# A change to a kernel

A Trainium2 kernel in raw Bass. Each change is traced through the code before it is run; then its result is given, and at the end why.

## The inputs

From the reference program:

~~~python
kernel_name = 'mk_perceiver_d2_seqx_r4_0c5ecc'
~~~

The reference program's inputs, by name, type and shape:

~~~text
x: float32 [16, 64, 256]
ctx_768: float32 [16, 1601, 192]
L0_xattn_wq: float32 [256, 256]
L0_xattn_bq: float32 [256]
L0_xattn_wk: float32 [192, 256]
L0_xattn_bk: float32 [256]
L0_xattn_wv: float32 [192, 256]
L0_xattn_bv: float32 [256]
L0_xattn_wo: float32 [256, 256]
L0_xattn_bo: float32 [256]
L0_attn_norm_w: float32 [256]
L0_attn_Wq: float32 [256, 1024]
L0_attn_Wkv: float32 [256, 1024]
L0_attn_Wout: float32 [512, 256]
L0_attn_q_gamma: float32 [16, 64]
L0_attn_k_gamma: float32 [8, 64]
L0_ffn_w1: float32 [256, 1024]
L0_ffn_b1: float32 [1024]
L0_ffn_w2: float32 [1024, 256]
L0_ffn_b2: float32 [256]
L1_xattn_Wq: float32 [256, 512]
L1_xattn_Wk: float32 [192, 512]
L1_xattn_Wv: float32 [192, 512]
L1_xattn_Wo: float32 [512, 256]
L1_xattn_bo: float32 [256]
L1_attn_t_k: float32 [256, 256]
L1_attn_t_v: float32 [256, 256]
L1_attn_t_q: float32 [256, 256]
L1_attn_W1: float32 [64, 256]
L1_attn_b1: float32 [64]
L1_attn_W2: float32 [256, 64]
L1_attn_b2: float32 [256]
L1_ffn_ln_gamma: float32 [256]
L1_ffn_ln_beta: float32 [256]
L1_ffn_router_w: float32 [8, 256]
L1_ffn_gate_up_w: float32 [8, 1536, 256]
L1_ffn_down_w: float32 [8, 256, 768]
L1_ffn_shared_gate_up_w: float32 [512, 256]
L1_ffn_shared_down_w: float32 [256, 256]
~~~

## The kernel

This version passes the check below. Parts that the changes do not touch are left out, as marked.

~~~python
from contextlib import ExitStack
import concourse.bass as bass
from concourse import mybir
F32 = mybir.dt.float32
F32R = mybir.dt.float32r
I32 = mybir.dt.int32
U32 = mybir.dt.uint32
ALU = mybir.AluOpType
ACT = mybir.ActivationFunctionType
AX = mybir.AxisListType
NB, NQ, D, DC, NK = 16, 64, 256, 192, 1601
NT = 8
KT = 13
# ... lines 14 to 18 left out
    def at(self, event=None, by=1):
        self.n += by
        if event is not None:
            self.value[event] = self.n
        return self.h
# ... lines 24 to 28 left out
    def then_inc(self, sem, by):
        return self
class Counting:
    def wait_ge(self, sem, value):
        return None
# ... lines 34 to 43 left out
    def wait_ge(self, sem, value):
        if value > 0 and self.met.get(id(sem), 0) < value:
            self.met[id(sem)] = value
            self.e.wait_ge(sem, value)
class Carve:
    def __init__(self, t, off=0):
        self.t, self.off = t, off
    def __call__(self, parts, *shape):
        n = 1
        for s in shape:
            n *= s
        v = self.t[0:parts, self.off:self.off + n]
        self.off += n
        if len(shape) == 2:
            v = v.rearrange("p (a b) -> p a b", b=shape[1])
        elif len(shape) == 3:
            v = v.rearrange("p (a b c) -> p a b c", b=shape[1], c=shape[2])
        assert self.off <= self.t.shape[1], (self.off, self.t.shape)
        return v
def flat(v):
    return v.rearrange("p a b -> p (a b)")
def mm(e, out, pairs, first=True, last=True):
    n = len(pairs)
    for i, (a, b) in enumerate(pairs):
        m = e.matmul(out, a, b, start=(first and i == 0), stop=(last and i == n - 1))
    return m
class Chip:
    def __init__(self, nc, d, out, ctx):
        self.nc, self.d, self.out, self.ctx, self.signals = nc, d, out, ctx, []
        self.ps = ctx.enter_context(nc.psum_tensor("ps", [128, 8, 512], F32))
# ... lines 74 to 76 left out
        self.hT = self.sb("hT", [128, 2, NT * 128])
        self.ident = self.sb("ident", [128, 128])
# ... lines 79 to 89 left out
        self.half = cc(128, 1)
# ... lines 91 to 97 left out
        self.dv, self.ac, self.po = self.sig("dve_own"), self.sig("act_own"), self.sig("pool_own")
        self.var, self.root, self.normed = self.sig("var"), self.sig("root"), self.sig("normed")
        self.hT_turned, self.hT_act, self.hT_dve = self.sig("hT_turned"), self.sig("hT_act"), self.sig("hT_dve")
        self.biased, self.x_new = self.sig("biased"), self.sig("x_new")
# ... lines 102 to 106 left out
        self.summed, self.o_out, self.o_norm, self.o_turned = self.sig("summed"), self.sig("o_out"), self.sig("o_norm"), self.sig("o_turned")
        self.projected, self.a_out = self.sig("projected"), self.sig("a_out")
        self.q_made, self.q_hi, self.q_out, self.q_diag = self.sig("q_made"), self.sig("q_hi"), self.sig("q_out"), self.sig("q_diag")
    def sb(self, name, shape, dt=F32):
        return self.ctx.enter_context(self.nc.sbuf_tensor(name, shape, dt))
# ... lines 112 to 114 left out
    def turn(self, e, out, v, k=128):
        return e.transpose(out, v, self.ident[0:k, 0:k])
def moments(c, e, w, tag, t):
    e.bn_stats(c.st[:, t, :], c.x[:, t, :]).then_inc(c.dv.at(), 1)
    w.wait_ge(*c.dv.now())
    e.bn_aggr(c.mv[:, t, :], c.st[:, t, :]).then_inc(c.dv.at(("moments", tag, t)), 1)
def root_pool(c, e, w, tag, t):
    ve, rs, s = c.ve[:, t:t + 1], c.rs[:, t:t + 1], c.ss2[:, t:t + 1]
    w.wait_ge(*c.dv(("moments", tag, t)))
    e.tensor_scalar(ve, c.mv[:, t, 1:2], 1e-5, None, ALU.add).then_inc(c.po.at(), 1)
    w.wait_ge(*c.po.now())
    w.wait_ge(*c.po("half"))
    e.tensor_tensor(rs, ve, c.half, ALU.pow).then_inc(c.po.at(), 1)
    w.wait_ge(*c.po.now())
    e.tensor_tensor(s, ve, rs, ALU.mult).then_inc(c.po.at(), 1)
    w.wait_ge(*c.po.now())
    e.tensor_tensor(s, s, rs, ALU.mult).then_inc(c.po.at(), 1)
    w.wait_ge(*c.po.now())
    e.tensor_scalar(s, s, -0.5, 1.5, ALU.mult, ALU.add).then_inc(c.po.at(), 1)
    w.wait_ge(*c.po.now())
    e.tensor_tensor(rs, rs, s, ALU.mult).then_inc(c.po.at(("rooted", tag, t)), 1)
    w.wait_ge(*c.po.now())
def norm_tile(c, e, w, tag, t):
    w.wait_ge(*c.po(("rooted", tag, t)))
    e.tensor_scalar(c.h[:, t, :], c.x[:, t, :], c.mv[:, t, 0:1], c.rs[:, t:t + 1],
                    ALU.subtract, ALU.mult).then_inc(c.normed.at((tag, t)), 1)
def norm_dve(c, e, w, tag, rms=False):
# ... lines 142 to 160 left out
def norm_act(c, e, w, tag, rms=False):
    w.wait_ge(*c.var(tag))
    e.activation(c.sd, c.ve, ACT.Sqrt).then_inc(c.root.at(tag), 1)
    if rms:
        w.wait_ge(*c.var((tag, "rms")))
        e.activation(c.sd, c.ve, ACT.Sqrt).then_inc(c.root.at((tag, "rms")), 1)
def turn_h_pe(c, e, w, tag, taken):
    n = 0
    for half in range(2):
        for k in range(2):
            w.wait_ge(*c.normed((tag, 4 * half + 3)))
            w.wait_ge(*c.in_const("small"))
            if n >= 2:
                w.wait_ge(*taken((tag, n - 2)))
            for i in range(4):
                m = c.turn(e, c.ps[:, n % 2, 128 * i:128 * i + 128], c.h[:, 4 * half + i, 128 * k:128 * k + 128])
            m.then_inc(c.hT_turned.at((tag, n)), 1)
            n += 1
def take_h_act(c, e, w, tag):
    for n in range(4):
        half, k = n // 2, n % 2
        w.wait_ge(*c.hT_turned((tag, n)))
        e.copy(c.hT[:, k, 512 * half:512 * half + 512], c.ps[:, n % 2, :]).then_inc(c.hT_act.at((tag, n)), 1)
def latents(c, first):
    nc, d, ps, hT = c.nc, c.d, c.ps, c.hT
    arena0, arenaR0 = first
    ar, arr = Carve(arena0), Carve(arenaR0)
# ... lines 188 to 193 left out
    V = [ar(128, KT, 256) for _ in range(2)]
# ... lines 195 to 204 left out
    N = 2 * NB
# ... lines 206 to 221 left out
    def turns(r):
        return (r + 1) // 2 if r % 2 and 0 <= (r + 1) // 2 < N else None
    def asks(r):
        return (r + 5) // 8 if (r + 5) % 8 == 0 and 1 <= (r + 5) // 8 < NT else None
    def projects(r):
        return NT - 1 if r == LAST else (r - 9) // 8 if r >= 9 and r % 8 == 1 else None
    bank = {}
    def at(*use):
        if use not in bank:
            bank[use] = len(bank) % 8
        return bank[use]
# ... lines 233 to 266 left out
    def sp(e, w):
# ... lines 268 to 290 left out
    def pe(e, w):
        emptied = {}
        def take(*use):
            b = at(*use)
            if b in emptied:
                w.wait_ge(*emptied[b])
            return b
# ... lines 298 to 664 left out
    def ended(w):
        w.wait_ge(*c.projected((x0, NT - 1)))
        w.wait_ge(*c.dv(("moments", x0, NT - 1)))
        w.wait_ge(*c.exp_a((x0, N - 1, 3, 3)))
        w.wait_ge(*added_p((N - 1, 3)))
# ... lines 670 to 673 left out
def selfattn(c, m, ended):
    d, ps, psf, hT = c.d, c.ps, c.psf, c.hT
# ... lines 676 to 678 left out
    ar, ah = Carve(m.sa), Carve(flat(c.h[:, :, :]))
# ... lines 680 to 686 left out
    at = Carve(m.sat)
# ... lines 688 to 696 left out
    def bank(t, i):
# ... lines 698 to 700 left out
    def sp(e, w):
        ended(w)
        e.dma_start(caus, d["causal"]).then_inc(in_caus.at("in", 16), 16)
# ... lines 704 to 799 left out
    def dve(e, w):
# ... lines 801 to 805 left out
        def project(t):
            w.wait_ge(*qkv(t))
            src = psf[:, 512 * bank(t, 0):512 * bank(t, 0) + 1536].rearrange("p (a c) -> p a c", c=64)
# ... lines 809 to 811 left out
        def norms(half):
            u = slice(4 * half, 4 * half + 4)
            w.wait_ge(*roots(half))
            e.tensor_scalar(s2[:, u, :], s2[:, u, :], 1e-12, None, ALU.max).then_inc(c.dv.at(), 1)
            w.wait_ge(*c.dv.now())
            e.reciprocal(s3[:, u, :], s2[:, u, :]).then_inc(inv.at(half), 1)
# ... lines 818 to 852 left out
        norm_dve(c, e, w, sa, rms=True)
        for half in range(2):
# ... lines 855 to 877 left out
    def act(e, w):
# ... lines 879 to 883 left out
        def project(t):
            src = psf[:, 512 * bank(t, 0):512 * bank(t, 0) + 1536].rearrange("p (a c) -> p a c", c=64)
# ... lines 886 to 891 left out
        def norms(half):
            u = slice(4 * half, 4 * half + 4)
            w.wait_ge(*sq_sum(4 * half + 3))
            e.activation(s2[:, u, :], s1[:, u, :], ACT.Sqrt).then_inc(roots.at(half), 1)
# ... lines 896 to 916 left out
        norm_act(c, e, w, sa, rms=True)
        for i, j in ((0, 1), (1, 0), (1, 1)):
            split_w(i, j)
        for half in range(2):
# ... lines 921 to 956 left out
    def over(w):
# ... lines 958 to 962 left out
def ffn(c, m, ended, then):
    d, ps = c.d, c.ps
# ... lines 965 to 970 left out
    ff = "ff"
    w_hi, w_lo = c.w_hi, c.w_lo
    up, gelu, g_hi, g_lo, down = c.sig("up"), c.sig("gelu"), c.sig("g_hi"), c.sig("g_lo"), c.sig("down")
    def sp(e, w):
        ended(w)
        for k in ("wq", "wk", "wv", "wo"):
            e.dma_start(m.X1[k], d["x1_" + k]).then_inc(c.in_x1.at(k, 16), 16)
        e.dma_start(c.biasb[:, :], d["f_b2"].partition_broadcast(128)).then_inc(c.in_bias[1].at("in", 16), 16)
        then.sp(e, w)
    def pe(e, w):
        ended(w)
        turn_h_pe(c, e, w, ff, c.hT_dve)
        for n in range(16):
            half, f = n // 8, n % 8
            u, o, bank = slice(512 * half, 512 * half + 512), slice(128 * f, 128 * f + 128), 2 + n % 4
# ... lines 986 to 991 left out
        for t in range(NT):
            bank, o = 6 + t % 2, slice(128 * t, 128 * t + 128)
# ... lines 994 to 1020 left out
    def act(e, w):
        ended(w)
        w.wait_ge(*c.in_ff("f_w2"))
        e.copy(w1h, m.fw1).then_inc(w_hi.at("w1"), 1)
        e.copy(w2h, m.fw2).then_inc(w_hi.at("w2"), 1)
        norm_act(c, e, w, ff)
        for n in range(4):
            half, k = n // 2, n % 2
            w.wait_ge(*c.hT_turned((ff, n)))
            e.copy(hTh[:, k, 512 * half:512 * half + 512], ps[:, n % 2, :]).then_inc(c.hT_act.at((ff, n)), 1)
        for n in range(16):
            half, f = n // 8, n % 8
            w.wait_ge(*up(n))
            if n >= 2:
                w.wait_ge(*g_lo(n - 2))
            e.activation(gs[n % 2], ps[:, 2 + n % 4, :], ACT.Gelu, bias=c.b1c[:, f:f + 1]).then_inc(gelu.at(n), 1)
            w.wait_ge(*gelu(n))
            e.copy(gTh[:, f, 512 * half:512 * half + 512], gs[n % 2]).then_inc(g_hi.at(n), 1)
        then.act(e, w)
    def pool(e, w):
        ended(w)
        for k, v, hi, lo in (("w1", m.fw1, w1h, w1l), ("w2", m.fw2, w2h, w2l)):
            w.wait_ge(*w_hi(k))
            e.tensor_tensor(lo, v, hi, ALU.subtract).then_inc(w_lo.at(k), 1)
        w.wait_ge(*c.in_bias[1]("in"))
        w.wait_ge(*c.normed((ff, NT - 1)))
        e.tensor_tensor(c.x[:, :, :], c.x[:, :, :], c.biasb[:, :].unsqueeze(1).broadcast_to([128, NT, D]),
                        ALU.add).then_inc(c.biased.at(ff), 1)
        for t in range(NT):
            then.pool(e, w, t)
    def split(w):
        w.wait_ge(*w_lo("w2"))
# ... lines 1053 to 1059 stand in the diff
    NP = H // 2
    NH = hpg * 64
    aw, ar, arr = Carve(m.wsb), Carve(m.arena), Carve(m.arenaR)
# ... lines 1063 to 1068 stand in the diff
    aT = ar(128, G, 128)
    mx4, mx = [ar(128, 4) for _ in range(2)], [ar(128, 1) for _ in range(2)]
    rc = [ar(128, 1) for _ in range(2)]
    c1h, c1l, c2 = [[arr(128, NK + 1)] for _ in range(3)]
    qh, ql = [arr(128, 2, H * 64) for _ in range(2)]
    for v in (c1h, c1l, c2):
# ... lines 1075 to 1081 stand in the diff
    absorbed, qa_hi, qa_lo = c.sig("absorbed"), c.sig("qa_hi"), c.sig("qa_lo")
    o_take, va_made = c.sig("o_take"), c.sig("va_made")
    def raw1(b):
        return rawB if b else P
# ... lines 1086 to 1094 left out
    def projects(n):
        m = n - 3
        return m // NP // 2 if m >= 0 and m % NP == NP - 1 and m // NP % 2 == 1 else None
    def asks(n):
# ... lines 1099 to 1105 stand in the diff
            w.wait_ge(*c.split_lo((x1, b - 1, 3)))
# ... lines 1107 to 1110 left out
    def load_cn(e, w, b):
        if b:
            w.wait_ge(*cn_made((b - 1, 3)))
# ... lines 1114 to 1116 left out
        e.dma_start(rawn[0:KL, 12, :], d["ctx"][b, 1536:NK, :]).then_inc(in_cn.at(b, 16), 16)
    def sp_ahead(e, w):
        sa_ended(w)
# ... lines 1120 to 1132 stand in the diff
                   [(W["wq"][:, k, 128 * g:128 * g + 128], hT[:, k, 128 * tile:128 * tile + 128]) for k in range(2)])
        p.then_inc(c.q_made.at((x1, tile)), 1)
    def absorb_pe(e, w, b, g):
        qs = flat(qbd[b % 2][:, g * hpg:(g + 1) * hpg, :])
        w.wait_ge(*c.q_diag((x1, b)))
        w.wait_ge(*c.in_x1("wo"))
# ... lines 1139 to 1152 stand in the diff
            for g in range(G):
                absorb_pe(e, w, 0, g)
# ... lines 1155 to 1164 stand in the diff
            bank7[0] = c.q_out((x1, tile))
        def absorb(b, g):
            w.wait_ge(*bank7[0])
            absorb_pe(e, w, b, g)
            bank7[0] = qa_lo((b, g))
        def turn_p(n, g):
            bank = 4 + g % 2
            w.wait_ge(*c.exp_b((x1, n)))
            w.wait_ge(*taken[bank])
# ... lines 1174 to 1178 left out
        def scores(n, i):
# ... lines 1180 to 1182 left out
            q, k = slice(128 * j, 128 * j + 128), slice(400 * i, 400 * i + u)
# ... lines 1184 to 1190 stand in the diff
            w.wait_ge(*c2_lo((b, i)))
# ... lines 1192 to 1197 left out
        def values(n, part):
            o, v = ps[:, 6, 0:386], cN[n // NP % 2]
            if part == 0:
                w.wait_ge(*c.p_lo((x1, n, 3)))
                w.wait_ge(*(c.o_norm((x1, n - 1)) if n else c.x_new(("ff", NT - 2))))
                w.wait_ge(*cn_made((n // NP, 3)))
# ... lines 1204 to 1211 left out
        def turn(n):
            w.wait_ge(*c.o_norm((x1, n)))
            w.wait_ge(*bank7[0])
            c.turn(e, ps[:, 7, 0:128], On[n % 2][:, 0:128])
            c.turn(e, ps[:, 7, 128:256], On[n % 2][:, 64:192]).then_inc(c.o_turned.at((x1, n)), 1)
            bank7[0] = o_take(n)
# ... lines 1218 to 1223 left out
        def project(tile):
            w.wait_ge(*c.a_out((x1, tile, G - 1)))
            w.wait_ge(*bank7[0])
            mm(e, ps[:, 7, 0:256], [(aT[:, g, :], W["wo"][:, g, :]) for g in range(G)]).then_inc(c.projected.at((x1, tile)), 1)
            bank7[0] = c.x_new((x1, tile))
        for n in range(N + 2):
# ... lines 1230 to 1234 left out
            if 1 <= n <= N:
                turn_p(n - 1, 0)
                turn_p(n - 1, 1)
# ... lines 1238 to 1243 stand in the diff
            if n < N:
                scores(n, 2)
# ... lines 1246 to 1263 stand in the diff
        w.wait_ge(*c.split_hi((x1, b, i)))
        e.tensor_tensor(c2[a][64:128, k], raw2[64:128, k], c2[a][64:128, k], ALU.subtract).then_inc(c2_lo.at((b, i)), 1)
    def queries_dve(e, w, tile):
# ... lines 1267 to 1269 left out
        e.tensor_copy(qT[tile % 2], ps[:, q_bank(tile), 0:128 * G].rearrange("p (g n) -> p g n", n=128)).then_inc(c.q_out.at((x1, tile)), 1)
    def absorb_dve(e, w, b, g):
        k = slice(g * NH, (g + 1) * NH)
        w.wait_ge(*qa_hi((b, g)))
        e.tensor_tensor(ql[:, :, k], ps[:, a_bank(b, g), 0:2 * NH].rearrange("p (a c) -> p a c", c=NH), qh[:, :, k],
                        ALU.subtract).then_inc(qa_lo.at((b, g)), 1)
# ... lines 1276 to 1278 left out
    def dve_ahead(e, w, t):
        if t == 0:
            up_ended(w)
            context_pads(e, 0)
        else:
            norm_tile(c, e, w, into, t - 1)
        if t in (1, 2, 4, 5):
            split_low(e, w, 0, (1, 2, 4, 5).index(t))
        if t == 3:
            queries_dve(e, w, 0)
        if t == 6:
            for g in range(G):
                absorb_dve(e, w, 0, g)
    def dve(e, w):
# ... lines 1293 to 1312 left out
        def turn(n):
            b, j = n // NP, n % NP
            k = slice(64 * (b % 2), 64 * (b % 2) + 64)
            w.wait_ge(*c.o_turned((x1, n)))
            if b >= 2:
                w.wait_ge(*va_made((b // 2 - 1, j)))
            e.tensor_copy(oBA[:, j, :, k], ps[:, 7, 64:192].rearrange("p (a q) -> p a q", a=2)).then_inc(o_take.at(), 1)
            e.tensor_copy(oM[0:64, j, k], ps[0:64, 7, 0:64]).then_inc(o_take.at(), 1)
            e.tensor_copy(oM[64:128, j, k], ps[64:128, 7, 192:256]).then_inc(o_take.at(n), 1)
        def project(tile):
            w.wait_ge(*c.projected((x1, tile)))
# ... lines 1324 to 1330 stand in the diff
        context_pads(e, 1)
        for n in range(N + 2):
            b, j = n // NP, n % NP
            if projects(n) is not None:
# ... lines 1335 to 1346 left out
            if n < N:
                maximum(n, 2)
                maximum(n, 3)
                w.wait_ge(*c.dv.now())
# ... lines 1351 to 1356 stand in the diff
                split_low(e, w, b + 1, j)
# ... lines 1358 to 1363 stand in the diff
        w.wait_ge(*c.in_ctx((x1, b)))
# ... lines 1365 to 1367 left out
        e.copy(c1h[a][:, k], raw1(b)[:, k]).then_inc(c.split_hi.at((x1, b, i, 1)), 1)
        e.copy(c2[a][:, k], raw2[:, k]).then_inc(c.split_hi.at((x1, b, i)), 1)
    def absorb_act(e, w, b, g):
        k = slice(g * NH, (g + 1) * NH)
        w.wait_ge(*absorbed((b, g)))
# ... lines 1373 to 1386 stand in the diff
        def p_high(n, g):
            k, u = (128, 512) if g < 3 else (KL, 128)
            w.wait_ge(*c.p_turned((x1, n, g)))
            if n:
                w.wait_ge(*c.summed((x1, n - 1)))
            e.copy(flat(PTh[0:k, 4 * g:4 * g + u // 128, :]), ps[0:k, 4 + g % 2, 0:u]).then_inc(c.p_hi.at((x1, n, g)), 1)
        def head_values(tile, g):
# ... lines 1394 to 1396 left out
            e.copy(aT[:, g, :], ps[:, 7, 0:128]).then_inc(c.a_out.at((x1, tile, g)), 1)
        for n in range(N + 2):
            b, j = n // NP, n % NP
# ... lines 1400 to 1405 stand in the diff
                w.wait_ge(*c.maxed((x1, n)))
# ... lines 1407 to 1412 left out
                             bias=mx[n % 2]).then_inc(c.exp_a.at((x1, n)), 1)
# ... lines 1414 to 1423 stand in the diff
        a, k = b % 2, piece(i)
        w.wait_ge(*c.split_hi((x1, b, i, 1)))
        e.tensor_tensor(c1l[a][:, k], raw1(b)[:, k], c1h[a][:, k], ALU.subtract).then_inc(c.split_lo.at((x1, b, i)), 1)
    def blockdiag(e, w, b):
        i = b % 2
        v = qT[b // 2 % 2][:, :, 64 * i:64 * i + 64]
        w.wait_ge(*c.q_out((x1, b // 2)))
        if b >= 2:
            w.wait_ge(*absorbed((b - 2, G - 1)))
        w.wait_ge(*c.in_const("small"))
        for g in range(G):
            a = e.tensor_tensor(qbd[i][:, g * hpg:(g + 1) * hpg, :], v[:, g, :].unsqueeze(1).broadcast_to([128, hpg, 64]),
                                c.mask1.unsqueeze(2).broadcast_to([128, hpg, 64]), ALU.mult)
            a.then_inc(c.q_diag.at((x1, b) if g == G - 1 else None), 1)
# ... lines 1438 to 1444 left out
    def pool(e, w):
        def split_keys(b, i):
# ... lines 1447 to 1451 left out
            for k, t in [(128, slice(t0, t1))] + ([(KL, slice(12, 13))] if i == 3 else []):
# ... lines 1453 to 1455 left out
                a.then_inc(cn_made.at((b, i)), 1)
        w.wait_ge(*c.x_new(("ff", NT - 1)))
# ... lines 1458 to 1460 left out
        for n in range(N):
            b, j = n // NP, n % NP
            if n == 2:
                w.wait_ge(*c.in_bias[2]("in"))
                w.wait_ge(*c.normed((into, NT - 1)))
                e.tensor_tensor(c.x[:, :, :], c.x[:, :, :], c.biasb[:, :].unsqueeze(1).broadcast_to([128, NT, D]),
                                ALU.add).then_inc(c.biased.at(x1), 1)
            if j == 0 and 1 <= b < NB - 1:
                blockdiag(e, w, b + 1)
# ... lines 1470 to 1492 stand in the diff
    drT, eb = ar(128, 2, 64), ar(128, 2, 64)
# ... lines 1494 to 1500 stand in the diff
    in_t, in_p, diff = c.sig("in_t"), c.sig("in_p"), c.sig("diff")
    made, taken_act, taken_dve = c.sig("t_made"), c.sig("t_act"), c.sig("t_dve")
# ... lines 1503 to 1509 left out
# ... lines 1510 to 1515 stand in the diff
        w.wait_ge(*taken(19))
        w.wait_ge(*taken(18))
    def cols(t):
        return slice(64 * t, 64 * t + 64)
# ... lines 1520 to 1523 left out
    def grams(t):
        if t <= 0:
            return (([1, 2], 4, 0),) if t < 0 else (([3, 4], 6, 0), ([5, 6, 7], 7, 0))
        return (([t + 7], 4, 128),) if t + 7 <= NB else ()
    def gram_of(t):
# ... lines 1529 to 1572 stand in the diff
                for k in range(2):
                    p = e.matmul(ps[0:64, bank, col + 128 * i + 64 * s.start:col + 128 * i + 128].rearrange("p (a b) -> p a b", b=64),
                                 zq[k][:, 0, cols(t - 1)], zq[k][:, s, cols(t)], start=(k == 0), stop=(k == 1))
# ... lines 1576 to 1605 left out
        def second(t):
# ... lines 1607 to 1631 left out
        def back(t):
            w.wait_ge(*res_t(t))
            w.wait_ge(*gram_out(min(t + 7, NB) if t else 1))
            if t:
                w.wait_ge(*updated(("W2", t - 1)))
            mm(e, ps[0:64, 4, 0:64], [(drT[:, k, :], W2[:, k, :]) for k in range(2)]).then_inc(dhid.at(t), 1)
        def turn_res(t):
# ... lines 1639 to 1641 left out
            for k in range(2):
                p = c.turn(e, ps[0:64, 5, 128 * k:128 * k + 128], drT[:, k, :])
# ... lines 1644 to 1646 left out
# ... lines 1647 to 1653 stand in the diff
# ... lines 1654 to 1668 left out
        w.wait_ge(*ans(NB - 1))
        for t in range(NT):
            if t >= 2:
                w.wait_ge(*c.x_new((tt, t - 2)))
# ... lines 1673 to 1685 stand in the diff
        def slope_of(t):
# ... lines 1687 to 1697 left out
# ... lines 1698 to 1712 stand in the diff
                w.wait_ge(*gW2T(t - 1))
                update(W2T[0:64], ps[0:64, 6, 0:256], "W2T", t - 1)
# ... lines 1715 to 1729 left out
            e.tensor_tensor(da[0:64], ps[0:64, 4, 0:64], hs[t % 2][0:64, 0:64], ALU.mult).then_inc(dact.at(t), 1)
# ... lines 1731 to 1734 left out
        w.wait_ge(*gW2T(NB - 1))
        update(W2T[0:64], ps[0:64, 6, 0:256], "W2T", NB - 1)
        for t in range(NT):
            w.wait_ge(*turned(t))
# ... lines 1739 to 1744 stand in the diff
            w.wait_ge(*b2_new(t))
            if t + 1 < NB:
# ... lines 1747 to 1749 left out
            for k in range(2):
                p = e.activation(an[:, k, :], ps[:, 3, 128 * k + 64:128 * k + 128], ACT.Identity, bias=b2s[(t + 1) % 2][:, k:k + 1])
                p.then_inc(answered.at(t if k else None), 1)
# ... lines 1753 to 1770 stand in the diff
# ... lines 1771 to 1774 left out
            e.activation(hg[0:64, span(t)], U(t)[:, span(t)], ACT.Gelu, bias=b1).then_inc(acted.at(t), 1)
            if t < NB:
# ... lines 1777 to 1788 left out
                e.copy(hs[t % 2][0:64], ps[0:64, 2, 0:128]).then_inc(h_taken.at(t), 1)
                w.wait_ge(*res_turned(t))
                e.copy(dr[0:64], ps[0:64, 5, 0:256]).then_inc(res.at(t), 1)
            if t:
                answer(t - 1)
    def pool(e, w):
        def answer(t):
            w.wait_ge(*answered(t))
            q = cols(t + 1)
            for k in range(2):
# ... lines 1799 to 1808 stand in the diff
        for t in range(NB):
            w.wait_ge(*acted(t))
            w.wait_ge(*u_act(("out", t)))
            e.tensor_tensor(hu, hg[0:64, 0:64], u, ALU.mult).then_inc(u_pool.at(("hu", t)), 1)
# ... lines 1813 to 1815 left out
            e.tensor_scalar(gb2, gb2, -C, None, ALU.mult).then_inc(c.po.at(), 1)
            w.wait_ge(*c.po.now())
# ... lines 1818 to 1825 left out
        answer(NB - 1)
    def over(w):
        w.wait_ge(*turned(NT - 1))
# ... lines 1829 to 1834 stand in the diff
    gu, dn, sgu, sdn, rw = m.gu, m.dn, m.sgu, m.sdn, m.rw
    ar = Carve(m.rest)
# ... lines 1837 to 1871 left out
    def sp(e, w):
        ended(w)
        for i in range(8):
            e.dma_start(dn[:, 1536 * i:1536 * i + 1536], d["m_dn"][i].rearrange("p a b -> p (a b)")).then_inc(in_dn.at(i, 16), 16)
        w.wait_ge(*c.normed((mo, NT - 1)))
        w.wait_ge(*c.zeroed("rows"))
        e.dma_start(c.xs_d[0:1024, :].rearrange("(t p) c -> p t c", p=128), c.h[:, :, :]).then_inc(h_out.at("h", 16), 16)
        for half in range(2):
            w.wait_ge(*c.x_new((mo, "shared", 4 * half + 3)))
            e.dma_start(rows_out[512 * half:512 * half + 512, :].rearrange("(t p) c -> p t c", p=128),
                        x[:, 4 * half:4 * half + 4, :]).then_inc(sum_out.at(half, 16), 16)
        w.wait_ge(*added(NS - 1))
    def pe(e, w):
# ... lines 1885 to 1938 left out
        def down(i):
            bank = (5, 7)[i % 2]
# ... lines 1941 to 2118 left out
        e.tensor_scalar(itu, texp[0:1, :], 7.0, 3072.0, ALU.min, ALU.mult).then_inc(routing.at("up"), 1)
# ... lines 2120 to 2167 left out
        for half in range(2):
# ... lines 2169 to 2205 left out
class Memory:
    pass
def program(nc, d, out):
    ctx = ExitStack()
    with ctx:
# ... lines 2211 to 2214 left out
        second = ExitStack()
        m.wsb = second.enter_context(nc.sbuf_tensor("wsb", [128, 9216], F32))
# ... lines 2217 to 2219 left out
        with ExitStack() as sa_ctx:
            m.sa = sa_ctx.enter_context(nc.sbuf_tensor("sa", [128, 20900], F32))
# ... lines 2222 to 2240 stand in the diff
        m.in_shared, m.in_gu, m.stored = c.sig("in_shared"), c.sig("in_gu"), c.sig("stored")
        x0_pe, x0_dve, x0_act, x0_pool, x0_sp, x0_over, ctx_done = latents(c, (arena0, arenaR0))
# ... lines 2243 to 2250 stand in the diff
            sa_pe(e, w)
            ff_pe(e, w)
            x1_pe(e, w)
# ... lines 2254 to 2289 left out
        for engine in (tensor, vector, scalar, gpsimd, sync):
# ... lines 2291 to 2309 left out
def layout(np, i):
# ... lines 2311 to 2359 left out
    first, second = wv[:, 0::2], wv[:, 1::2]
# ... lines 2361 to 2393 left out
~~~

## The check

Each version is built for the chip and then run in the instruction-level simulator with its race detector on. The run must end, and the outputs must be finite and agree with the reference within bounds. A version can fail by a data race, a semaphore race, a deadlock, NaN or inf, wrong values, a read of memory that it has not written, or a refusal by the build. The simulator fills memory that was never written with NaN and refuses most reads of bytes that still belong to an earlier tile.

## Change 1, to the kernel above

~~~diff
--- before.py
+++ after.py
@@ -1053,7 +1053,7 @@
     def upped(w):
         w.wait_ge(*up(15))
     return pe, dve, act, pool, sp, split, upped
-def xattn(c, m, ahead, sa_ended, w_split, up_ended):
+def xattn(c, m, ahead, sa_ended, w_split, up_ended, then):
     d, ps, hT, W = c.d, c.ps, c.hT, m.X1
     G, hpg = 4, 2
     H = G * hpg
@@ -1063,6 +1063,7 @@
     raw2, P, rawn = aw(128, NK), aw(128, NK), aw(128, KT, 192)
     qT = [aw(128, G, 128) for _ in range(2)]
     qbd = [aw(128, H, 64) for _ in range(2)]
+    rawB = ar(128, NK)
     oBA, oM = aw(128, G, 2, 128), ar(128, G, 128)
     On = [ar(128, 192) for _ in range(2)]
     Ol = ar(128, 192)
@@ -1075,7 +1076,6 @@
         v.append(arr(128, NK + 1))
     cN = [arr(128, KT, 386) for _ in range(2)]
     PTh, PTl = [arr(128, KT, 128) for _ in range(2)]
-    rawB = ar(128, NK)
     x1, into = "x1", "into x1"
     N = NP * NB
     in_cn, c2_lo, cn_made = c.sig("in_cn"), c.sig("c2_lo"), c.sig("cn_made")
@@ -1099,7 +1099,11 @@
         b = n // NP + 1
         return b // 2 if n % NP == 0 and b < NB and b % 2 == 0 else None
     def turns(n):
-        return (n + 5) // 8 if (n + 5) % 8 == 0 and 1 <= (n + 5) // 8 < NT else None
+        if n % 8 == 3 and n // 8 + 1 < NT:
+            return into, n // 8 + 1
+        return ("into tt", n // 8 - 1) if n % 8 == 5 and 1 <= n // 8 < NT else None
+    def norms(n):
+        return n // 8 - 1 if n % 8 == 3 and 1 <= n // 8 < NT else None
     def load_raw(e, w, b):
         if b:
             w.wait_ge(*c.split_hi((x1, b - 1, 3)))
@@ -1120,13 +1124,15 @@
         load_raw(e, w, 0)
         load_cn(e, w, 0)
     def sp(e, w):
+        w.wait_ge(*c.x_new(("ff", NT - 1)))
+        then.sp(e, w)
         w.wait_ge(*c.biased("ff"))
         e.dma_start(c.biasb[:, :], d["x1_bo"].partition_broadcast(128)).then_inc(c.in_bias[2].at("in", 16), 16)
         for b in range(1, NB):
             load_raw(e, w, b)
             load_cn(e, w, b)
     def queries_pe(e, w, tile):
-        w.wait_ge(*c.hT_act((x1, tile)))
+        w.wait_ge(*c.hT_act((into, tile)))
         w.wait_ge(*c.in_x1("wo"))
         for g in range(G):
             p = mm(e, ps[:, q_bank(tile), 128 * g:128 * g + 128],
@@ -1139,14 +1145,14 @@
         for part in range(2):
             p = e.matmul(ps[:, a_bank(b, g), NH * part:NH * part + NH], W["wk"][:, g, 128 * part:128 * part + 128], qs, start=True, stop=True)
         p.then_inc(absorbed.at((b, g)), 1)
-    def turn_tile_pe(e, w, tile):
-        w.wait_ge(*c.normed((into, tile)))
+    def turn_tile_pe(e, w, tag, tile, bank=7):
+        w.wait_ge(*c.normed((tag, tile)))
         for k in range(2):
-            p = c.turn(e, ps[:, 7 if tile else 0, 128 * k:128 * k + 128], c.h[:, tile, 128 * k:128 * k + 128])
-        p.then_inc(c.hT_turned.at((x1, tile)), 1)
+            p = c.turn(e, ps[:, bank, 128 * k:128 * k + 128], c.h[:, tile, 128 * k:128 * k + 128])
+        p.then_inc(c.hT_turned.at((tag, tile)), 1)
     def pe_ahead(e, w, t):
         if t == 2:
-            turn_tile_pe(e, w, 0)
+            turn_tile_pe(e, w, into, 0, 0)
         if t == 3:
             queries_pe(e, w, 0)
         if t == 5:
@@ -1155,10 +1161,10 @@
     def pe(e, w):
         bank7 = [c.x_new(("ff", NT - 1))]
         taken = {4: qa_lo((0, 2)), 5: qa_lo((0, 3))}
-        def turn_tile(tile):
+        def turn_tile(tag, tile):
             w.wait_ge(*bank7[0])
-            turn_tile_pe(e, w, tile)
-            bank7[0] = c.hT_act((x1, tile))
+            turn_tile_pe(e, w, tag, tile)
+            bank7[0] = c.hT_act((tag, tile))
         def queries(tile):
             w.wait_ge(*bank7[0])
             queries_pe(e, w, tile)
@@ -1184,7 +1190,7 @@
             if n:
                 w.wait_ge(*(c.exp_a if i < 3 else c.exp_b)((x1, n - 1)))
             else:
-                w.wait_ge(*(c.hT_act((x1, 0)), c.q_out((x1, 0)), qa_lo((0, 0)), qa_lo((0, 1)))[i])
+                w.wait_ge(*(c.hT_act((into, 0)), c.q_out((x1, 0)), qa_lo((0, 0)), qa_lo((0, 1)))[i])
             w.wait_ge(*qa_lo((b, j)))
             w.wait_ge(*c.split_hi((x1, b, i)))
             w.wait_ge(*c.split_lo((x1, b, i)))
@@ -1238,6 +1244,8 @@
             if n < N:
                 scores(n, 0)
                 scores(n, 1)
+            if turns(n) is not None:
+                turn_tile(*turns(n))
             if 1 <= n <= N:
                 turn_p(n - 1, 2)
                 turn_p(n - 1, 3)
@@ -1246,18 +1254,20 @@
                 scores(n, 3)
             if n >= 2:
                 turn(n - 2)
+            if n > N:
+                then.pe(e, w, 2)
             if 1 <= n <= N:
                 values(n - 1, 0)
             if has_values(n):
                 head_values(*has_values(n))
-            if turns(n) is not None:
-                turn_tile(turns(n))
             if 1 <= n <= N:
                 values(n - 1, 1)
             if n < N and b + 1 < NB:
                 absorb(b + 1, j)
             if 1 <= n <= N:
                 values(n - 1, 2)
+            if n >= N:
+                then.pe(e, w, 2 * (n - N) + 1)
         project(NT - 1)
     def split_low(e, w, b, i):
         a, k = b % 2, piece(i)
@@ -1324,7 +1334,7 @@
             w.wait_ge(*c.biased(x1))
             e.tensor_tensor(c.x[:, tile, :], ps[:, 7, 0:256], c.x[:, tile, :], ALU.add).then_inc(c.x_new.at((x1, tile)), 1)
             w.wait_ge(*c.x_new((x1, tile)))
-            moments(c, e, w, x1, tile)
+            moments(c, e, w, "into tt", tile)
         for a in range(2):
             for col, v in ((192, 1.0), (193, 0.0)):
                 e.memset(cN[a][:, :, col:col + 1].bitcast(F32), v).then_inc(c.dv.at("x1 pads"), 1)
@@ -1351,6 +1361,9 @@
                 e.tensor_reduce(mx[n % 2], mx4[n % 2], AX.X, ALU.max, negate=True).then_inc(c.maxed.at((x1, n)), 1)
             if n == 1:
                 norm_tile(c, e, w, into, NT - 1)
+                then.dve(e, w)
+            if norms(n) is not None:
+                norm_tile(c, e, w, "into tt", norms(n))
             if n >= 2:
                 turn(n - 2)
             if n < N and b + 1 < NB:
@@ -1358,6 +1371,7 @@
                 absorb_dve(e, w, b + 1, j)
             if 1 <= n <= N:
                 values(n - 1)
+        then.dve_last(e, w)
         project(NT - 1)
     def split_act(e, w, b, i):
         a, k = b % 2, piece(i)
@@ -1373,14 +1387,14 @@
         if b:
             w.wait_ge(*c.scored((x1, (b - 1) * NP + g, 3)))
         e.copy(qh[:, :, k], ps[:, a_bank(b, g), 0:2 * NH].rearrange("p (a c) -> p a c", c=NH)).then_inc(qa_hi.at((b, g)), 1)
-    def take_tile(e, w, tile):
-        w.wait_ge(*c.hT_turned((x1, tile)))
-        e.copy(hT[:, :, 128 * tile:128 * tile + 128], ps[:, 7 if tile else 0, 0:256].rearrange("p (k n) -> p k n", k=2)
-               ).then_inc(c.hT_act.at((x1, tile)), 1)
+    def take_tile(e, w, tag, tile, bank=7):
+        w.wait_ge(*c.hT_turned((tag, tile)))
+        e.copy(hT[:, :, 128 * tile:128 * tile + 128], ps[:, bank, 0:256].rearrange("p (k n) -> p k n", k=2)
+               ).then_inc(c.hT_act.at((tag, tile)), 1)
     def act_ahead(e, w):
         for i in range(4):
             split_act(e, w, 0, i)
-        take_tile(e, w, 0)
+        take_tile(e, w, into, 0, 0)
         for g in range(G):
             absorb_act(e, w, 0, g)
     def act(e, w):
@@ -1400,6 +1414,9 @@
             if 1 <= n <= N:
                 p_high(n - 1, 0)
                 p_high(n - 1, 1)
+            if turns(n) is not None:
+                take_tile(e, w, *turns(n))
+            if 1 <= n <= N:
                 p_high(n - 1, 2)
                 p_high(n - 1, 3)
             if n < N:
@@ -1414,10 +1431,10 @@
                 e.activation(P[:, 1200:NK], ps[:, 3, 0:401], ACT.Exp, bias=mx[n % 2]).then_inc(c.exp_b.at((x1, n)), 1)
                 if b + 1 < NB:
                     split_act(e, w, b + 1, j)
+            if n > N:
+                then.act(e, w)
             if has_values(n):
                 head_values(*has_values(n))
-            if turns(n) is not None:
-                take_tile(e, w, turns(n))
             if n < N and b + 1 < NB:
                 absorb_act(e, w, b + 1, j)
     def split_pool(e, w, b, i):
@@ -1470,23 +1487,24 @@
             if b + 1 < NB:
                 split_pool(e, w, b + 1, j)
                 split_keys(b + 1, j)
+            if projects(n) is not None:
+                root_pool(c, e, w, "into tt", projects(n))
     def over(w):
         w.wait_ge(*c.projected((x1, NT - 1)))
-        w.wait_ge(*c.dv(("moments", x1, NT - 1)))
-        w.wait_ge(*c.a_out((x1, NT - 1, G - 1)))
-        w.wait_ge(*cn_made((NB - 1, 3)))
+        w.wait_ge(*c.x_new((x1, NT - 1)))
+    def summed_up(w):
+        w.wait_ge(*c.summed((x1, N - 1)))
     ahead.pe, ahead.dve, ahead.act, ahead.pool, ahead.sp = pe_ahead, dve_ahead, act_ahead, pool_ahead, sp_ahead
-    return pe, dve, act, pool, sp, over
-def memory(c, m, ended):
+    return pe, dve, act, pool, sp, over, summed_up, turn_tile_pe, take_tile
+def memory(c, m, then, ended, summed_up, turn_tile_pe, take_tile):
     d, ps, hT = c.d, c.ps, c.hT
-    ar = Carve(m.third)
-    tk, tv, tq = ar(128, 2, 256), ar(128, 2, 256), ar(128, 2, 256)
-    W1T, W2T, W2 = ar(128, 2, 64), ar(128, 256), ar(128, 2, 64)
+    ar, aw, ag = Carve(m.third), Carve(m.tw), Carve(m.fourth)
+    tk, tv, tq, wd = [aw(128, 2, 256) for _ in range(4)]
+    W1T, W2T, W2 = aw(128, 2, 64), aw(128, 256), aw(128, 2, 64)
     zq = [ar(128, 2, 1088) for _ in range(2)]
     eT = ar(128, 2, 1024)
     z = ar(128, NB, 256)
-    wd = ar(128, 2, 256)
-    gram, minus = ar(128, NB, 128), ar(128, 1)
+    gram, minus = ag(128, NB, 128), ag(128, 1)
     hg, sl, da, dr = ar(128, 128), ar(64, 64), ar(128, 64), ar(128, 256)
     u, sq, th, hu, cu, nu, de, ph, rc = [ar(64, 64) for _ in range(9)]
     hs = [ar(128, 128) for _ in range(2)]
@@ -1494,7 +1512,7 @@
     an = ar(128, 2, 64)
     gb2 = ar(128, 2)
     b1s, b2s = [c.tb1, ar(64, 1)], [c.tb2, ar(128, 2)]
-    tt = "tt"
+    tt, into = "tt", "into tt"
     C = 0.001 * 2.0 / (NQ * D)
     C0 = 0.3989422804014327
     TINY = 1e-30
@@ -1510,6 +1528,8 @@
     updated, e_biased, b2_new = c.sig("updated"), c.sig("e_biased"), c.sig("b2_new")
     ans, answered, b1_new = c.sig("ans"), c.sig("answered"), c.sig("b1_new")
     turned = c.sig("t_turned")
+    parts_of = [(what, k2, 0) for what in "zqe" for k2 in range(2)] + [("turn", j, None) for j in range(4)]
+    parts_of += [(what, k2, 1) for what in "zqe" for k2 in range(2)] + [("turn", j, None) for j in range(4, 8)]
     def taken(n):
         return taken_act(n) if n % 2 else taken_dve(n)
     def inputs_done(w):
@@ -1529,44 +1549,46 @@
         return {1: 1, 2: 1, 3: 3, 4: 3, 5: 5, 6: 5, 7: 5}.get(t, t)
     def U(t):
         return ps[0:64, t % 2, :]
-    def sp(e, w):
-        ended(w)
+    def sp_ahead(e, w):
         for dst, k in ((tk, "t_k"), (tv, "t_v"), (tq, "t_q")):
             e.dma_start(dst, d[k]).then_inc(in_t.at(k, 16), 16)
         for dst, k in ((W1T, "t_W1T"), (W2T[0:64], "t_W2T"), (W2, "t_W2")):
             e.dma_start(dst, d[k]).then_inc(in_p.at(k, 16), 16)
+    def sp(e, w):
+        ended(w)
         w.wait_ge(*c.zeroed("rows"))
         for dst, k in ((m.sgu, "m_sgu"), (m.sdn, "m_sdn"), (m.rw, "m_rw"), (c.zeros[:, 0:137], "mc2"), (m.mc, "mc")):
             e.dma_start(dst, d[k]).then_inc(m.in_shared.at(k, 16), 16)
         for i in range(8):
             e.dma_start(m.gu[:, 3072 * i:3072 * i + 3072], d["m_gu"][i].rearrange("p a b -> p (a b)")).then_inc(m.in_gu.at(i, 16), 16)
-    def pe(e, w):
-        ended(w)
-        turn_h_pe(c, e, w, tt, c.hT_act)
-        def from_tokens(V, n):
-            for k2 in range(2):
-                for half in range(2):
-                    w.wait_ge(*c.hT_act((tt, 3)))
-                    w.wait_ge(*in_t("t_q"))
-                    if n >= 4:
-                        w.wait_ge(*taken(n - 4))
-                    mm(e, ps[:, n % 4, :], [(V[:, k, 128 * k2:128 * k2 + 128], hT[:, k, 512 * half:512 * half + 512])
-                                            for k in range(2)]).then_inc(made.at(n), 1)
-                    n += 1
-        from_tokens(tk, 0)
-        from_tokens(tq, 4)
-        for n in range(8, 16):
+    def part(e, w, n):
+        what, k2, half = parts_of[n]
+        if n >= 4:
             w.wait_ge(*taken(n - 4))
-            w.wait_ge(*taken(2))
-            w.wait_ge(*taken(3))
+        if what == "turn":
+            first_z = 0 if k2 < 4 else 10
+            w.wait_ge(*taken(first_z))
+            w.wait_ge(*taken(first_z + 1))
             for i in range(2):
                 for k in range(2):
-                    p = c.turn(e, ps[0:64, n % 4, 256 * i + 128 * k:256 * i + 128 * k + 128], zq[k][:, 0, cols(2 * (n - 8) + i)])
-            p.then_inc(made.at(n), 1)
-        w.wait_ge(*diff("in"))
-        from_tokens(wd, 16)
-        w.wait_ge(*taken(6))
-        w.wait_ge(*taken(7))
+                    p = c.turn(e, ps[0:64, n % 4, 256 * i + 128 * k:256 * i + 128 * k + 128], zq[k][:, 0, cols(2 * k2 + i)])
+        else:
+            w.wait_ge(*c.hT_act((into, 4 * half + 3)))
+            w.wait_ge(*in_t("t_q"))
+            w.wait_ge(*diff("in"))
+            V = {"z": tk, "q": tq, "e": wd}[what]
+            p = mm(e, ps[:, n % 4, :], [(V[:, k, 128 * k2:128 * k2 + 128], hT[:, k, 512 * half:512 * half + 512]) for k in range(2)])
+        p.then_inc(made.at(n), 1)
+    def pe_ahead(e, w, i):
+        summed_up(w)
+        part(e, w, i - 1)
+    def pe(e, w):
+        for n in range(3, 8):
+            part(e, w, n)
+        w.wait_ge(*c.x_new(("x1", NT - 1)))
+        turn_tile_pe(e, w, into, NT - 1)
+        for n in range(8, 20):
+            part(e, w, n)
         def gram_products(steps, bank, col):
             for i, t in enumerate(steps):
                 s = both(t)
@@ -1647,7 +1669,7 @@
         w.wait_ge(*c.in_const("small"))
         w.wait_ge(*in_p("t_W2"))
         w.wait_ge(*c.dv("gram pad"))
-        w.wait_ge(*c.po("rest"))
+        w.wait_ge(*c.po("gram rest"))
         first(0)
         gram_products(*grams(0)[0])
         for t in range(NB + 1):
@@ -1673,13 +1695,26 @@
             for k in range(2):
                 p = c.turn(e, ps[:, t % 2, 128 * k:128 * k + 128], zq[k][:, 1, 64 + 128 * t:192 + 128 * t])
             p.then_inc(turned.at(t), 1)
-    def places(n):
-        if n < 8:
-            o = 64 * (n // 4) + 512 * (n % 2)
-            return zq[n // 2 % 2][:, n // 4, o:o + 512], ps[:, n % 4, :]
-        if n >= 16:
-            return eT[:, n // 2 % 2, 512 * (n % 2):512 * (n % 2) + 512], ps[:, n % 4, :]
-        return flat(z[0:64, 2 * (n - 8):2 * (n - 8) + 2, :]), ps[0:64, n % 4, :]
+    def take(e, w, n):
+        what, k2, half = parts_of[n]
+        w.wait_ge(*made(n))
+        if what == "turn":
+            dst, src = flat(z[0:64, 2 * k2:2 * k2 + 2, :]), ps[0:64, n % 4, :]
+        elif what == "e":
+            dst, src = eT[:, k2, 512 * half:512 * half + 512], ps[:, n % 4, :]
+        else:
+            i = "zq".index(what)
+            dst, src = zq[k2][:, i, 64 * i + 512 * half:64 * i + 512 * half + 512], ps[:, n % 4, :]
+        if n % 2:
+            e.copy(dst, src).then_inc(taken_act.at(n), 1)
+        else:
+            e.tensor_copy(dst, src).then_inc(taken_dve.at(n), 1)
+    def dve_ahead(e, w):
+        w.wait_ge(*in_t("t_q"))
+        e.tensor_tensor(wd, tk, tv, ALU.subtract).then_inc(diff.at("in"), 1)
+    def dve_last(e, w):
+        for n in (0, 2):
+            take(e, w, n)
     def dve(e, w):
         def update(dst, src, what, t):
             e.scalar_tensor_tensor(dst, src, -C, dst, ALU.mult, ALU.add).then_inc(updated.at((what, t)), 1)
@@ -1698,15 +1733,11 @@
             e.scalar_tensor_tensor(ph, ph, C0, nu, ALU.mult, ALU.add).then_inc(c.dv.at(), 1)
             w.wait_ge(*c.dv.now())
             e.tensor_tensor(sl, ph, rc, ALU.mult).then_inc(slope.at(t), 1)
-        ended(w)
-        norm_dve(c, e, w, tt)
-        w.wait_ge(*in_t("t_q"))
-        e.tensor_tensor(wd, tk, tv, ALU.subtract).then_inc(diff.at("in"), 1)
+        take(e, w, 4)
+        norm_tile(c, e, w, into, NT - 1)
         e.memset(minus[0:64], -C).then_inc(c.dv.at("gram pad"), 1)
-        for n in range(0, 20, 2):
-            dst, src = places(n)
-            w.wait_ge(*made(n))
-            e.tensor_copy(dst, src).then_inc(taken_dve.at(n), 1)
+        for n in range(6, 20, 2):
+            take(e, w, n)
         w.wait_ge(*in_p("t_W2"))
         for t in range(NB):
             if t:
@@ -1739,6 +1770,10 @@
             e.tensor_tensor(c.x[:, t, :], ps[:, t % 2, 0:256], c.x[:, t, :], ALU.add).then_inc(c.x_new.at((tt, t)), 1)
             w.wait_ge(*c.x_new((tt, t)))
             moments(c, e, w, tt, t)
+    def act_ahead(e, w):
+        summed_up(w)
+        e.activation(an[:, 0, 0:1], c.ident[:, 0:1], ACT.Gelu).then_inc(c.ac.at(), 1)
+        take(e, w, 1)
     def act(e, w):
         def answer(t):
             w.wait_ge(*rec(t + 1))
@@ -1753,18 +1788,16 @@
         def take_gram(steps, bank, col):
             w.wait_ge(*gram_made(steps[0]))
             w.wait_ge(*c.dv("gram pad"))
-            w.wait_ge(*c.po("rest"))
+            w.wait_ge(*c.po("gram rest"))
             n, a = len(steps), 64 * both(steps[0]).start
             e.activation(gram[0:64, steps[0] - 1:steps[0] - 1 + n, a:128],
                          ps[0:64, bank, col:col + 128 * n].rearrange("p (a b) -> p a b", b=128)[:, :, a:128],
                          ACT.Identity, scale=-C, bias=minus[0:64]).then_inc(gram_out.at(steps[0]), 1)
-        ended(w)
-        norm_act(c, e, w, tt)
-        take_h_act(c, e, w, tt)
-        for n in range(1, 20, 2):
-            dst, src = places(n)
-            w.wait_ge(*made(n))
-            e.copy(dst, src).then_inc(taken_act.at(n), 1)
+        for n in (3, 5, 7):
+            take(e, w, n)
+        take_tile(e, w, into, NT - 1)
+        for n in range(9, 20, 2):
+            take(e, w, n)
         take_gram(*grams(-1)[0])
         w.wait_ge(*c.in_const("small"))
         for t in range(NB + 1):
@@ -1799,10 +1832,14 @@
                 e.tensor_tensor(zq[k][:, 1, q], an[:, k, :], zq[k][:, 1, q], ALU.add).then_inc(ans.at(t if k else None), 1)
         def bias_e(t):
             e.tensor_tensor(eb, eT[:, :, cols(t)], b2s[t % 2].unsqueeze(2).broadcast_to([128, 2, 64]), ALU.add).then_inc(e_biased.at(t), 1)
-        ended(w)
-        for v in (flat(z[64:128]), flat(gram[64:128]), minus[64:128], W2T[64:128], hg[64:128], da[64:128], dr[64:128], hs[0][64:128], hs[1][64:128]):
+        summed_up(w)
+        for v in (flat(z[64:128]), W2T[64:128], hg[64:128], da[64:128], dr[64:128], hs[0][64:128], hs[1][64:128]):
             e.memset(v, 0.0).then_inc(c.po.at("rest"), 1)
         w.wait_ge(*c.po("rest"))
+        root_pool(c, e, w, into, NT - 1)
+        for v in (flat(gram[64:128]), minus[64:128]):
+            e.memset(v, 0.0).then_inc(c.po.at("gram rest"), 1)
+        w.wait_ge(*c.po("gram rest"))
         inputs_done(w)
         w.wait_ge(*c.in_const("small"))
         bias_e(0)
@@ -1829,6 +1866,7 @@
         w.wait_ge(*c.dv(("moments", tt, NT - 1)))
         w.wait_ge(*acted(NB))
         w.wait_ge(*ans(NB - 1))
+    then.pe, then.dve, then.dve_last, then.act, then.sp = pe_ahead, dve_ahead, dve_last, act_ahead, sp_ahead
     return pe, dve, act, pool, sp, over
 def moe(c, m, ended):
     d, ps, hT, x = c.d, c.ps, c.hT, c.x
@@ -2222,19 +2260,22 @@
             with ExitStack() as pr_ctx:
                 m.sap = pr_ctx.enter_context(nc.sbuf_tensor("sap", [128, 12288], F32R))
             m.sat = sa_ctx.enter_context(nc.sbuf_tensor("sat", [128, 7168], F32))
-        wx = Carve(second.enter_context(nc.sbuf_tensor("wx", [128, 5184], F32)))
+        wx = Carve(second.enter_context(nc.sbuf_tensor("wx", [128, 4608], F32)))
         m.X1 = dict(wq=wx(128, 2, 512), wk=wx(128, 4, 256), wv=wx(128, 4, 3, 128), wo=wx(128, 4, 256))
         with ExitStack() as ff_ctx:
             m.ffa = ff_ctx.enter_context(nc.sbuf_tensor("ffa", [128, 28672], F32R))
             m.ffg = ff_ctx.enter_context(nc.sbuf_tensor("ffg", [128, 1024], F32))
-        m.arenaR = second.enter_context(nc.sbuf_tensor("arenaR", [128, 27080], F32R))
+        m.arenaR = second.enter_context(nc.sbuf_tensor("arenaR", [128, 25024], F32R))
+        second.enter_context(nc.sbuf_tensor("place_of_tw", [128, 2560], F32))
         m.arena = second.enter_context(nc.sbuf_tensor("arena", [128, 2400 + NK], F32))
         second.close()
         m.gu = c.sb("gu", [128, 8 * 3072])
         cs = Carve(c.sb("cs", [128, 1880 + NS]))
         m.sgu, m.sdn, m.rw, m.mc = cs(128, 2, 512), cs(128, 2, 256), cs(128, 2, 8), cs(128, 328 + NS)
         with ExitStack() as third:
-            m.third = third.enter_context(nc.sbuf_tensor("third", [128, 17400], F32))
+            m.third = third.enter_context(nc.sbuf_tensor("third", [128, 12368], F32))
+            m.tw = third.enter_context(nc.sbuf_tensor("tw", [128, 2560], F32))
+            m.fourth = third.enter_context(nc.sbuf_tensor("fourth", [128, 2049], F32))
         m.dn = c.sb("dn", [128, 8 * 1536])
         m.rest = c.sb("rest", [128, 6800])
         m.irest = c.sb("irest", [128, 72], I32)
@@ -2243,8 +2284,9 @@
         sa_pe, sa_dve, sa_act, sa_pool, sa_sp, sa_over = selfattn(c, m, x0_over)
         ahead = Memory()
         ff_pe, ff_dve, ff_act, ff_pool, ff_sp, ff_split, ff_upped = ffn(c, m, sa_over, ahead)
-        x1_pe, x1_dve, x1_act, x1_pool, x1_sp, x1_over = xattn(c, m, ahead, sa_over, ff_split, ff_upped)
-        tt_pe, tt_dve, tt_act, tt_pool, tt_sp, tt_over = memory(c, m, x1_over)
+        then = Memory()
+        x1_pe, x1_dve, x1_act, x1_pool, x1_sp, x1_over, x1_summed, turn_tile, take_tile = xattn(c, m, ahead, sa_over, ff_split, ff_upped, then)
+        tt_pe, tt_dve, tt_act, tt_pool, tt_sp, tt_over = memory(c, m, then, x1_over, x1_summed, turn_tile, take_tile)
         mo_pe, mo_dve, mo_act, mo_pool, mo_sp = moe(c, m, tt_over)
         def tensor(e, w):
             x0_pe(e, w)
~~~

### Trace

1. The hunks in order.
- xattn takes `then`. `rawB` becomes the first carve of the arena after the `aw` carves.
- `turns` returns (tag, tile), and `norms` is new.
- SP issues `then.sp` after `x_new(("ff", 7))`.
- `turn_tile_pe` and `take_tile` gain a tag and a bank. Their events become ("into", tile) style.
- The turn moves ahead of `turn_p(n-1, 2)` on PE and between the `p_high` pairs on ACT.
- PE gains `then.pe` at n = 64, 65. DVE gains `then.dve`, `norm_tile` and `dve_last`. ACT gains `then.act`. Pool gains `root_pool`.
- `over` shrinks to two waits.
- memory carves from `third`, `tw` and `fourth`. Twenty `part`/`take` pairs replace the old order, in banks n % 4. The Pool memsets split into "rest" and "gram rest".
- program: wx 4608, arenaR 25024, `place_of_tw` 2560, third 12368, tw 2560, fourth 2049.

2. Carve sums. wx: 1024 + 1024 + 1536 + 1024 = 4608, exact. arenaR: 3·1602 = 4806, qh and ql 2048 → 6854, second copies → 11660, cN 2·5018 → 21696, PTh/PTl 2·1664 → 25024, exact. tw: 4·512 + 128 + 256 + 128 = 2560, exact. fourth: 2048 + 1 = 2049, exact. third: zq 4352, eT → 6400, z → 10496, hg, sl, da, dr → 11008, nine of 64 → 11584, hs → 11840, drT/eb → 12096, an, gb2 and the two small ones → 12229, under 12368. No carve assertion fires.

3. Does tw lie on its reserved place? From the base of `second`: wsb 0–9216, wx –13824, arenaR –38848, place –41408, arena –45409. After the close, by plain sums of the sizes: gu 24576, cs to 26456+NS, third to 38824+NS. With NS = 24 tw begins at 38848, exactly the place. NS is in an omitted line; the plain sums meet at 24. The old total of `second` was 45481, so that layout shrinks.

4. Who held the tw bytes before `then.sp`? ffa spans 13824–42496 and covers them. SP waits `x_new(("ff", NT-1))`, which DVE raises after the last down product; gelu, splits and PE reads of ffa lie before it. arenaR and ffa still start together, so the ahead buffers (c1, c2, qh, ql at 0–6854) keep their relation. `rawB` at arena 0–1601 covers ffa's end and part of ffg, but its first load, b = 1, comes after x_new and `biased("ff")`. These accesses are ordered.

5. third over live x1 memory: it starts at arenaR 12656. zq[0] lies in cN[0], zq[1] in both cN, eT in cN[1], z in cN[1] and PTh, the small buffers in PTh/PTl. The first writers are DVE `take(0)`, ACT `take(1)` and `an`, and the Pool memsets. PE part 0 follows `summed_up(w)`, hence made(0) implies the last values product; ACT and Pool wait on summed themselves. summed(63) ends PE's cN and PT reads, and `cn_made`, `p_hi` and `p_lo` precede it. Every early writer is behind that wait.

6. fourth covers rawB and oM up to column 447. Pool memsets gram only after `root_pool(c, e, w, into, NT - 1)`, which waits moments of tile 7, so x_new, projected and a_out have happened. DVE's `minus` memset follows its own projected wait. The old single "rest" event would have been too early here; the consumers now wait `c.po("gram rest")`.

7. Loops by hand. projects: n = 10, 18, …, 58 give tiles 0–6; tile 7 is outside the loop. norms: n = 11, …, 59 give 0–6. turns: n = 3, …, 51 give (into, 1..7); n = 13, …, 61 give ("into tt", 0..6). Tile 7 is rooted, normed, turned and taken in memory. No event is missing or doubled.

8. Are c.h, c.rs, c.mv and hT free at n = 11, 13? Tile 0's moments follow x_new(x1, 0), after projected. The turn of (into, 0) and queries(0) precede that on PE, and norm_tile(into, 0) precedes it on DVE. Pool's rs write waits those moments, and DVE's h write waits rooted. hT columns are rewritten after hT_turned, behind the queries in PE's matmul order. Clean for a middle tile too: tile 3 at n = 35, 37 against its query turn at n = 19.

9. Could Pool's root block a cycle? At n = 10 Pool waits DVE project(0), which needs PE at the head of n = 10. That uses splits of b = 2, made at Pool n = 4..7, and q_diag of b = 3, made at n = 8. DVE's norm at 11 needs Pool 10, whose split needs ACT 10. No edge points forward.

10. Bank 7 after the move: at n = 13 `turn_tile` waits qa_lo from n = 12; ACT takes it between p_high(12, 1) and p_high(12, 2), matching PE's order; turn(11) then waits hT_act. project runs at n % 8 = 2 and queries at 4, so neither falls on a turn step 3 or 5.

11. Tail. n = 64: PE does values(63), then part 0 in bank 0. turn_p(63) waited exp_b(63), so banks 0–3 are read out. n = 65: PE turn(63), part 1, head values, part 2; ACT take(1) before head values; DVE turn(63) and later take(0), take(2). made(1) comes before PE's head values, so ACT is not stuck; made(2) needs a_out and o_take(63), both given before DVE blocks. project(7) follows.

12. memory. Parts 3–7 need taken up to 3, of which the last, taken(3), is given by ACT's first take. PE waits x_new(x1, 7) and normed(7); DVE takes 4 then norms; ACT takes 3, 5, 7, then the tile. Part 10 needs taken(6) and hT_act(7). All are reachable.

13. Mapping: part 0 z k0, 1 z k1, 2–3 q, 4–5 e, 6–9 turns of cols 0–7, 10–15 the second half, 16–19 cols 8–15. A turn waits taken 0, 1 or 10, 11: both k of z. The removed `taken(6)`/`taken(7)` guarded q before the first gram; part 18 waits taken(14), part 19 taken(15), and each engine counts in order, so q (2, 3, 12, 13) is in. inputs_done still ends at 18, 19.

14. The shortened `over` gates gu (arenaR to 10752) and cs after it (below 12656). Nothing live remains in those bytes.

15. Operands: wd = tk − tv is SBUF fp32 from partition 0, after in_t at its full total 48. The turn writes fp32. Pool reads no PSUM. `c.ident` was loaded long before the warm Gelu. Tags "into" and "into tt" have writers for every wait shown; the old ("moments", x1, ·) has no reader left in print.

16. No fault found. The riskiest access is the early write of zq, z and the small buffers over cN/PT, closed by `w.wait_ge(*c.summed((x1, N - 1)))`. What remains is NS and the omitted PE lines before first(0). The forecast is a pass.

Verdict before the run: it passes the check (chance of passing: 82 in 100).

### Result

The version passed the check. It also gave the right result on a Trainium2 chip.

## Why change 1 passed

A near version failed with a data race:

~~~text
RaceCondition: Single-core race (core 0)
WRITE(arena) without proper synchronization with prior op WRITE(tw) that updates s_in_p to 48, but this WRITE only waited on s_in_p >= 0. Both are SDMA packets (numbered per (queue, engine) ring, over the whole run, in the order their producers registered them): prior is packets on HWDGE queue of SP (qSPDynamicHW) engines 0,1,2,3,4,5,6,7,8,9,10,11,12,13,14,15 (#79 on engine 0); current is packets on HWDGE queue of SP (qSPDynamicHW) engines 0,1,2,3,4,5,6,7,8,9,10,11,12,13,14,15 (#81 on engine 0): same ring (engine 0), but no packet from #79 up to (not including) #81 carries DMB or WB, and a bit [cut]
[cut]
~~~

From that version to this one (the hunks that bear on the fault; 10 others are left out):

~~~diff
--- before.py
+++ after.py
@@ -2274,5 +2274,5 @@
         m.sgu, m.sdn, m.rw, m.mc = cs(128, 2, 512), cs(128, 2, 256), cs(128, 2, 8), cs(128, 328 + NS)
         with ExitStack() as third:
-            m.third = third.enter_context(nc.sbuf_tensor("third", [128, 12369], F32))
+            m.third = third.enter_context(nc.sbuf_tensor("third", [128, 12368], F32))
             m.tw = third.enter_context(nc.sbuf_tensor("tw", [128, 2560], F32))
             m.fourth = third.enter_context(nc.sbuf_tensor("fourth", [128, 2049], F32))
~~~

The easiest place to break is the address of `tw`. `then.sp` loads the test-time weights into it while x1 is still running, so its 2560 columns must lie exactly on `place_of_tw`. From the base of `second`, that place is 9216 + 4608 + 25024 = 38848 to 41408, where `arena` begins. In the later layout the sizes before `tw` add up to 24576 + 1880 + NS + 12368, which is 38848 if NS is 24. The line that keeps it right is `m.third = third.enter_context(nc.sbuf_tensor("third", [128, 12368], F32))`.

The near version had 12369 there. That pushes the end of `tw`, the last carve `W2`, past 41408 into the first columns of `arena`, which are the first columns of `rawB`. SP loads `W2` in `sp_ahead`, raising `in_p` to 48, and later issues `load_raw(e, w, 1)` into `rawB` with no wait on `in_p`. The message names exactly this: WRITE(arena) after WRITE(tw) with `s_in_p >= 0`. It does not name the tiles `W2` and `rawB`; those are likely, from the sizes.

The rule is in the DMA skill page: two DMAs on one queue are not ordered, and only the full completion count orders them. The passing version needs no wait because the bytes are disjoint. It also passed on the chip.

The trace in hindsight. The forecast was right. Step 3 decided it: it placed `tw` at 38848, and step 4 cleared the former holders of those bytes. Step 3 rested on NS = 24, inferred because its line is left out; the pass together with the near version's overlap after one added column supports the place of `tw`, not that value. Step 16 ranked the early writes behind `summed` as riskiest, while the near run shows that the exact size of `third` guards as much. The pass settles for this build the doubts about the place of `tw` and the left-out PE lines.

To carry over. When a change prefetches into a buffer of a later layout while the earlier layout is live, compare the columns where each tensor of both layouts really starts and ends, not only sums of sizes, and check the neighbours at each end, since two DMAs of one queue into a shared column need a completion wait.
